# Software-pipeline rework of the smoothing and convolution stages: distance and alpha moved into the next block, last convolution of each image but the last carried into the next round

A Trainium2 kernel in raw Bass, reviewed for correctness before it was run.

## The reference

~~~python
import numpy as np
import jax
import jax.numpy as jnp
def _softmax(x, axis=-1):
    return jax.nn.softmax(x, axis=axis)
def _gelu(x):
    return jax.nn.gelu(x, approximate=True)
def _silu(x):
    return jax.nn.silu(x)
def _sigmoid(x):
    return jax.nn.sigmoid(x)
def _layernorm(x, axis=-1, eps=1e-5):
    m = jnp.mean(x, axis=axis, keepdims=True)
    v = jnp.var(x, axis=axis, keepdims=True)
    return (x - m) / jnp.sqrt(v + eps)
def _scatter_add(tgt, idx, src, axis=0):
    return tgt.at[idx].add(src)
def _segment_sum(src, seg, n):
    return jax.ops.segment_sum(src, seg, n)
kernel_name = 'mk_conv_seq_d1_conv_nchw256_db4037'
def setup_inputs(seed: int = 0):
    np.random.seed(seed)
    _w = jnp.asarray
    def _rec_inputs():
        import jax
        import jax.numpy as jnp
        _gk = jax.random.key(seed)
        x = -7.109e-05 + 0.9999 * jax.random.normal(jax.random.fold_in(_gk, 1), (16, 256, 128, 128), jnp.float32)
        return x
    x = _rec_inputs()
    def _L0_conv_setup():
        import jax, jax.numpy as jnp
        import numpy as np
        EPS = 1e-12
        NUM_CLASSES = 80
        def _l2_normalize(x, axis):
            n = jnp.sqrt(jnp.sum(x * x, axis=axis, keepdims=True))
            return x / jnp.maximum(n, EPS)
        key = jax.random.key(seed)
        k1, k2, k3, k4 = jax.random.split(key, 4)
        B, C, H, W = (16, 256, 128, 128)
        N = NUM_CLASSES
        features = jax.random.normal(k1, (B, C, H, W), dtype=jnp.float32)
        centroids = jax.random.normal(k2, (N, C), dtype=jnp.float32)
        fc_w = jax.random.normal(k3, (C, C, 1, 1), dtype=jnp.float32) * 0.02
        fc_b = jax.random.normal(k4, (C,), dtype=jnp.float32) * 0.01
        return {'features': features, 'centroids': centroids, 'fc_w': fc_w, 'fc_b': fc_b}
    _L0_conv_all = _L0_conv_setup()
    _L0_conv_in = {k: v for k, v in _L0_conv_all.items() if k in ('centroids', 'fc_w', 'fc_b', )}
    del _L0_conv_all
    return {
        "x": x,
        "L0_conv_centroids": _L0_conv_in["centroids"],
        "L0_conv_fc_w": _L0_conv_in["fc_w"],
        "L0_conv_fc_b": _L0_conv_in["fc_b"],
    }
def reference(x, L0_conv_centroids, L0_conv_fc_w, L0_conv_fc_b):
    import jax
    import jax.numpy as jnp
    def _L0_conv_ref(features, centroids, fc_w, fc_b):
        import jax, jax.numpy as jnp
        import numpy as np
        EPS = 1e-12
        NUM_CLASSES = 80
        def _l2_normalize(x, axis):
            n = jnp.sqrt(jnp.sum(x * x, axis=axis, keepdims=True))
            return x / jnp.maximum(n, EPS)
        N = centroids.shape[0]
        sim = jnp.einsum('bchw,nc->bnhw', _l2_normalize(features, axis=1), _l2_normalize(centroids, axis=1))
        idx = jnp.argmax(sim, axis=1)
        mask = jax.nn.one_hot(idx, N, axis=1, dtype=features.dtype)
        sum_x = jnp.einsum('bnhw,bchw->bnc', mask, features)
        count = jnp.sum(mask, axis=(2, 3))[:, :, None]
        cent = sum_x / jnp.maximum(count, 1.0)
        delta = jnp.einsum('bnhw,bnc->bchw', mask, cent) - features
        alpha = jnp.exp(-jnp.mean(jnp.square(delta), axis=1, keepdims=True))
        x = features + alpha * delta
        out = jnp.einsum('bchw,oc->bohw', x, fc_w[:, :, 0, 0]) + fc_b[None, :, None, None]
        return jax.nn.relu(out)
    def _gn(v, G=32, eps=1e-5):
        B_, C_, H_, W_ = v.shape
        g = v.reshape(B_, G, C_ // G, H_, W_)
        m = jnp.mean(g, axis=(2, 3, 4), keepdims=True)
        s = jnp.var(g, axis=(2, 3, 4), keepdims=True)
        return ((g - m) / jnp.sqrt(s + eps)).reshape(v.shape)
    def _ln_c(v, eps=1e-6):
        m = jnp.mean(v, axis=1, keepdims=True)
        s = jnp.var(v, axis=1, keepdims=True)
        return (v - m) / jnp.sqrt(s + eps)
    def _ln_t(v, eps=1e-5):
        m = jnp.mean(v, axis=-1, keepdims=True)
        s = jnp.var(v, axis=-1, keepdims=True)
        return (v - m) / jnp.sqrt(s + eps)
    def _to_tokens(v):
        B_, C_, H_, W_ = v.shape
        return v.reshape(B_, C_, H_ * W_).transpose(0, 2, 1)
    def _from_tokens(t, like):
        B_, C_, H_, W_ = like.shape
        return t.transpose(0, 2, 1).reshape(B_, C_, H_, W_)
    x = _L0_conv_ref(x, L0_conv_centroids, L0_conv_fc_w, L0_conv_fc_b)
    return x
_drawn_inputs = setup_inputs
def setup_inputs(seed=0):
    import zlib
    import numpy as np
    out = dict(_drawn_inputs(seed))
    spreads = {}
    factors = {}
    for name, (base, spread) in spreads.items():
        noise = np.random.default_rng([zlib.crc32(name.encode()), seed]).standard_normal(out[name].shape)
        drawn = base * np.exp(spread * noise) if base else spread * noise
        out[name] = jnp.asarray(drawn.astype(out[name].dtype))
    for name, factor in factors.items():
        out[name] = (out[name] * factor).astype(out[name].dtype)
    return out
~~~

## The kernel before

This version passed the check below.

~~~python
from contextlib import ExitStack
import concourse.bass as bass
from concourse import mybir
FP32 = mybir.dt.float32
FP32R = mybir.dt.float32r
BF16 = mybir.dt.bfloat16
I32 = mybir.dt.int32
ALU = mybir.AluOpType
ACT = mybir.ActivationFunctionType
AX_X = mybir.AxisListType.X
EPS = 1e-12
def centre_smoothing_conv_kernel(nc, x, centroids, fc_w, fc_b, out):
    B, C, H, W = x.shape
    N = centroids.shape[0]
    O = fc_w.shape[0]
    P = 128
    KC = C // P
    OC = O // P
    PIX = 512
    T = PIX // P
    BLOCKS = H * W // PIX
    U = 4
    GROUPS = BLOCKS // U
    CX = C + 2
    x_v = x.rearrange("b (k p) h w -> b p k (h w)", p=P)
    out_v = out.rearrange("b (k p) h w -> b p k (h w)", p=P)
    ctx = ExitStack()
    with ctx:
        def sb(name, shape, dt=FP32):
            return ctx.enter_context(nc.sbuf_tensor(name, shape, dt))
        def pb(name, shape, dt=FP32):
            return ctx.enter_context(nc.psum_tensor(name, shape, dt))
        def sem(name):
            return ctx.enter_context(nc.semaphore(name))
        image = sb("image", [P, BLOCKS, KC, PIX])
        stage = sb("stage", [P, U, KC, PIX])
        ranks = sb("ranks", [P, BLOCKS, T])
        x_hi = sb("x_hi", [P, 2, T, CX], FP32R)
        x_lo = sb("x_lo", [P, 2, T, C], FP32R)
        mask = sb("mask", [P, 2, T, N], FP32R)
        mask16 = sb("mask16", [P, T, N], BF16)
        tied = sb("tied", [P, T, N], BF16)
        rank = sb("rank", [P, T, N], BF16)
        order = sb("order", [P, T, N], BF16)
        best = sb("best", [P, T])
        best_rank = sb("best_rank", [P, T])
        mask_t = sb("mask_t", [N, PIX], FP32R)
        delta = sb("delta", [P, KC, PIX])
        square = sb("square", [P, KC, PIX])
        sq_sum = square[:, 0]
        alpha = square[:, 1]
        moved = sb("moved", [P, KC, PIX])
        moved_hi = sb("moved_hi", [P, KC, PIX], FP32R)
        moved_lo = sb("moved_lo", [P, KC, PIX], FP32R)
        result = sb("result", [P, 2, OC, PIX])
        centre = sb("centre", [N, C])
        centre_hi = sb("centre_hi", [N, C], FP32R)
        centre_lo = sb("centre_lo", [N, C], FP32R)
        count = sb("count", [N, 2])
        class_t = sb("class_t", [P, KC, N])
        w_hi = sb("w_hi", [P, KC, O], FP32R)
        w_lo = sb("w_lo", [P, KC, O], FP32R)
        bias = sb("bias", [P, OC])
        zeros = sb("zeros", [P, CX], FP32R)
        ones = sb("ones", [P, P])
        ident = sb("ident", [P, P])
        ident16 = sb("ident16", [P, P], BF16)
        norm = sb("norm", [N, 6])
        cent_in = centre[:, :]
        cent_sq = square[0:N, 0, 0:C]
        w_in = delta[:, :, 0:C]
        order_i = moved[:, 0, 0:T * N].bitcast(I32)
        sim_ps = pb("sim_ps", [P, T, N])
        xt_ps = [pb(f"xt_ps{n}", [P, T // 2, C]) for n in range(2)]
        sum_ps = pb("sum_ps", [N, CX])
        centre_ps = [pb(f"centre_ps{n}", [P, PIX]) for n in range(KC)]
        dist_ps = centre_ps[0]
        conv_ps = [pb(f"conv_ps{n}", [P, PIX]) for n in range(OC)]
        mt_ps = conv_ps[1][:, 0:PIX // 2].bitcast(BF16)
        s_const = sem("s_const")
        s_in = sem("s_in")
        s_setup_act = sem("s_setup_act")
        s_setup_dve = sem("s_setup_dve")
        s_setup_pe = sem("s_setup_pe")
        s_load = [sem(f"s_load{n}") for n in range(U)]
        s_copy = [sem(f"s_copy{n}") for n in range(U)]
        s_store = [sem(f"s_store{n}") for n in range(2)]
        s_sim = sem("s_sim")
        s_xt = sem("s_xt")
        s_best = sem("s_best")
        s_kept = sem("s_kept")
        s_mask = sem("s_mask")
        s_mask16 = sem("s_mask16")
        s_hi = sem("s_hi")
        s_lo = sem("s_lo")
        s_sum = sem("s_sum")
        s_cchain = sem("s_cchain")
        s_centre = sem("s_centre")
        s_mt = sem("s_mt")
        s_mtc = sem("s_mtc")
        s_cpix = sem("s_cpix")
        s_delta = sem("s_delta")
        s_square = sem("s_square")
        s_sqsum = sem("s_sqsum")
        s_dist = sem("s_dist")
        s_alpha = sem("s_alpha")
        s_scaled = sem("s_scaled")
        s_moved = sem("s_moved")
        s_moved_hi = sem("s_moved_hi")
        s_moved_lo = sem("s_moved_lo")
        s_conv = sem("s_conv")
        s_result = sem("s_result")
        block = ctx.enter_context(nc.Block())
        def rounds(eng, group, finish, begin=lambda b1: None):
            begin(0)
            group(0, None, 0, True)
            with eng.Fori(1, GROUPS) as j:
                group(0, None, j, False)
            finish(0, None)
            with eng.Fori(1, B) as b:
                begin(b)
                group(b, b - 1, 0, True)
                with eng.Fori(1, GROUPS) as j:
                    group(b, b - 1, j, False)
                finish(b, b - 1)
            group(None, B - 1, 0, True)
            with eng.Fori(1, GROUPS) as j:
                group(None, B - 1, j, False)
            finish(None, B - 1)
        def start(eng, *counters):
            for counter in counters:
                eng.sem_inc(counter, 1)
        def done(n):
            return n + 1
        def landed(n):
            return (n + 1) * 16
        def nth(b, j, u):
            return b * BLOCKS + j * U + u
        def place(j, u):
            return bass.ds(j * U + u, 1)
        @block.sync
        def _(sp):
            for counter in (*s_load, *s_copy, *s_store):
                sp.sem_inc(counter, 16)
            sp.dma_start(cent_in, centroids).then_inc(s_in, 16)
            sp.dma_start(w_in, fc_w.rearrange("(k p) c h w -> p k (c h w)", p=P)).then_inc(s_in, 16)
            sp.dma_start(bias[:, :], fc_b.rearrange("(k p) -> p k", p=P),
                         allow_slow_non_contiguous=True).then_inc(s_in, 16)
            with sp.Fori(0, B) as b:
                with sp.Fori(0, GROUPS) as j:
                    for u in range(U):
                        sp.wait_ge(s_copy[u], landed(b * GROUPS + j))
                        sp.dma_start(stage[:, u], x_v[b, :, :, bass.ds((j * U + u) * PIX, PIX)]
                                     ).then_inc(s_load[u], 16)
        @block.gpsimd
        def _(pool):
            start(pool, s_sqsum, s_moved_lo)
            nc.gpsimd.memset(ident[:, :], 0.0).then_inc(s_const, 1)
            pool.wait_ge(s_const, 1)
            nc.gpsimd.affine_select(out=ident[:, :], in_=ident[:, :], compare_op=ALU.not_equal, fill=1.0, base=0,
                                    pattern=[[-1, P]], channel_multiplier=1).then_inc(s_const, 1)
            nc.gpsimd.iota(order_i, pattern=[[0, T], [-1, N]], base=N,
                           channel_multiplier=0).then_inc(s_const, 1)
            pool.wait_ge(s_const, 3)
            nc.gpsimd.tensor_copy(ident16[:, :], ident[:, :]).then_inc(s_const, 1)
            nc.gpsimd.tensor_copy(order[:, :, :].rearrange("p t n -> p (t n)"), order_i).then_inc(s_const, 1)
            nc.gpsimd.memset(ones[:, :], 1.0).then_inc(s_const, 1)
            nc.gpsimd.memset(zeros[:, :].bitcast(FP32), 0.0).then_inc(s_const, 1)
            nc.gpsimd.memset(x_hi[:, :, :, C:CX].bitcast(FP32), 1.0).then_inc(s_const, 1)
            def rests(n):
                for k in range(KC):
                    pool.wait_ge(s_moved_hi, done(n * KC + k + 1))
                    nc.gpsimd.tensor_tensor(moved_lo[:, k], moved[:, k], moved_hi[:, k].bitcast(FP32),
                                            ALU.subtract).then_inc(s_moved_lo, 1)
            def group(b1, b2, j, first):
                for u in range(U):
                    if b2 is not None:
                        h = nth(b2, j, u)
                        if not (first and u == 0):
                            rests(h - 1)
                        pool.wait_ge(s_square, done((h + 1) * KC))
                        nc.gpsimd.tensor_tensor(sq_sum, square[:, 0], square[:, 1], ALU.add).then_inc(s_sqsum, 1)
            def finish(b1, b2):
                if b2 is not None:
                    rests(nth(b2, GROUPS, -1))
            rounds(pool, group, finish)
        @block.scalar
        def _(act):
            start(act, s_hi, s_mtc, s_square, s_alpha, s_moved_hi, s_result)
            act.wait_ge(s_in, 48)
            nc.scalar.activation(cent_sq, cent_in, ACT.Square, accum_out=norm[:, 0:1]).then_inc(s_setup_act, 1)
            act.wait_ge(s_setup_act, 1)
            nc.scalar.activation(norm[:, 1:2], norm[:, 0:1], ACT.Sqrt).then_inc(s_setup_act, 1)
            for k in range(KC):
                act.wait_ge(s_setup_pe, k + 1)
                nc.scalar.activation(w_hi[:, k, :], conv_ps[k][:, 0:O], ACT.Copy).then_inc(s_setup_act, 1)
            def upper(n, k):
                act.wait_ge(s_moved, done(n * KC + k + 1))
                nc.scalar.activation(moved_hi[:, k], moved[:, k], ACT.Copy).then_inc(s_moved_hi, 1)
            def upper_x(g, u, n):
                act.wait_ge(s_xt, done(2 * g + n + 1))
                nc.scalar.activation(x_hi[:, u % 2, 2 * n:2 * n + 2, 0:C], xt_ps[n][:, :, :], ACT.Copy).then_inc(s_hi, 1)
            def convolved(b2, j, u):
                n = nth(b2, j, u)
                slot = u % 2
                act.wait_ge(s_store[slot], landed(b2 * (BLOCKS // 2) + j * (U // 2) + u // 2))
                for m, o in enumerate(reversed(range(OC))):
                    act.wait_ge(s_conv, done(n * OC + m + 1))
                    nc.scalar.activation(result[:, slot, o], conv_ps[o][:, :], ACT.Relu,
                                         bias=bias[:, o:o + 1]).then_inc(s_result, 1)
                act.wait_ge(s_result, done((n + 1) * OC))
                act.dma_start(out_v[b2, :, :, bass.ds((j * U + u) * PIX, PIX)], result[:, slot]
                              ).then_inc(s_store[slot], 16)
            def keep(j, u):
                act.dma_start(image[:, place(j, u)].rearrange("p a k n -> p (a k n)"),
                              stage[:, u % U].rearrange("p k n -> p (k n)")).then_inc(s_copy[u % U], 16)
            def group(b1, b2, j, first):
                for u in range(U):
                    behind = not (first and u == 0)
                    if b1 is not None:
                        g = nth(b1, j, u)
                    if b2 is None:
                        upper_x(g, u, 0)
                        upper_x(g, u, 1)
                        keep(j, u)
                        continue
                    h = nth(b2, j, u)
                    act.wait_ge(s_mt, done(h + 1))
                    nc.scalar.activation(mask_t[:, :], mt_ps[0:N, :], ACT.Copy).then_inc(s_mtc, 1)
                    if behind:
                        upper(h - 1, 0)
                    if b1 is not None:
                        upper_x(g, u, 0)
                    if behind:
                        upper(h - 1, 1)
                    if b1 is not None:
                        upper_x(g, u, 1)
                        if behind:
                            keep(j, u - 1)
                    for k in range(KC):
                        act.wait_ge(s_delta, done(h * KC + k + 1))
                        nc.scalar.activation(square[:, k], delta[:, k], ACT.Square).then_inc(s_square, 1)
                    if behind:
                        convolved(b2, j, u - 1)
                    act.wait_ge(s_dist, done(h + 1))
                    nc.scalar.activation(alpha, dist_ps[:, :], ACT.Exp, scale=-1.0 / C).then_inc(s_alpha, 1)
            def finish(b1, b2):
                if b2 is not None:
                    for k in range(KC):
                        upper(nth(b2, GROUPS, -1), k)
                    if b1 is not None:
                        keep(GROUPS, -1)
                    convolved(b2, GROUPS, -1)
            rounds(act, group, finish)
            for slot in range(2):
                act.wait_ge(s_store[slot], landed(B * BLOCKS // 2))
        @block.vector
        def _(dve):
            start(dve, s_best, s_kept, s_mask, s_mask16, s_lo, s_cchain, s_centre, s_delta, s_scaled, s_moved)
            squared, root, r, s = (norm[:, n:n + 1] for n in range(4))
            steps = [0]
            def then(ins):
                steps[0] += 1
                ins.then_inc(s_setup_dve, 1)
                dve.wait_ge(s_setup_dve, steps[0])
            dve.wait_ge(s_setup_act, 2)
            then(nc.vector.tensor_scalar(root, root, EPS, None, ALU.max))
            then(nc.vector.reciprocal(r, root))
            then(nc.vector.tensor_tensor(s, squared, r, ALU.mult))
            then(nc.vector.tensor_tensor(s, s, root, ALU.add))
            then(nc.vector.tensor_scalar(s, s, 0.5, EPS, ALU.mult, ALU.max))
            then(nc.vector.reciprocal(r, s))
            then(nc.vector.tensor_scalar(cent_sq, cent_in, r, None, ALU.mult))
            dve.wait_ge(s_setup_pe, KC + 1)
            then(nc.vector.tensor_copy(class_t[:, :, :], sim_ps[:, 0:KC, :]))
            for k in range(KC):
                dve.wait_ge(s_setup_act, 3 + k)
                then(nc.vector.tensor_tensor(w_lo[:, k, :], conv_ps[k][:, 0:O], w_hi[:, k, :].bitcast(FP32),
                                             ALU.subtract))
            dve.wait_ge(s_const, 8)
            def per_class(v):
                return v.unsqueeze(2).to_broadcast([P, T, N])
            def move(n, j, u):
                dve.wait_ge(s_alpha, done(n + 1))
                for k in range(KC):
                    nc.vector.tensor_tensor(delta[:, k], delta[:, k], alpha, ALU.mult).then_inc(s_scaled, 1)
                for k in range(KC):
                    dve.wait_ge(s_scaled, done(n * KC + k + 1))
                    nc.vector.tensor_tensor(moved[:, k], image[:, place(j, u), k].rearrange("p a n -> p (a n)"),
                                            delta[:, k], ALU.add).then_inc(s_moved, 1)
            def rest_x(g, u, n):
                dve.wait_ge(s_hi, done(2 * g + n + 1))
                nc.vector.tensor_tensor(x_lo[:, u % 2, 2 * n:2 * n + 2, :], xt_ps[n][:, :, :],
                                        x_hi[:, u % 2, 2 * n:2 * n + 2, 0:C].bitcast(FP32),
                                        ALU.subtract).then_inc(s_lo, 1)
            def group(b1, b2, j, first):
                for u in range(U):
                    if b2 is not None:
                        h = nth(b2, j, u)
                        dve.wait_ge(s_kept, done(h + 1))
                        nc.vector.tensor_tensor(mask16[:, :, :], order[:, :, :],
                                                per_class(ranks[:, place(j, u)].rearrange("p a t -> p (a t)")),
                                                ALU.is_equal).then_inc(s_mask16, 1)
                        if not (first and u == 0):
                            move(h - 1, j, u - 1)
                    if b1 is not None:
                        g = nth(b1, j, u)
                        dve.wait_ge(s_sim, done(g + 1))
                        nc.vector.reduce_max(best[:, :], sim_ps[:, :, :], AX_X).then_inc(s_best, 1)
                    if b2 is not None:
                        dve.wait_ge(s_copy[u], landed(b2 * GROUPS + j + 1))
                        dve.wait_ge(s_moved, done(h * KC))
                        for k in range(KC):
                            dve.wait_ge(s_cpix, done(h * KC + k + 1))
                            nc.vector.tensor_tensor(delta[:, k], centre_ps[k][:, :],
                                                    image[:, place(j, u), k].rearrange("p a n -> p (a n)"),
                                                    ALU.subtract).then_inc(s_delta, 1)
                    if b1 is not None:
                        dve.wait_ge(s_best, done(4 * g + 1))
                        nc.vector.tensor_tensor(tied[:, :, :], sim_ps[:, :, :], per_class(best[:, :]),
                                                ALU.is_equal).then_inc(s_best, 1)
                        rest_x(g, u, 0)
                        dve.wait_ge(s_best, done(4 * g + 2))
                        nc.vector.tensor_tensor(rank[:, :, :], tied[:, :, :], order[:, :, :],
                                                ALU.mult).then_inc(s_best, 1)
                        rest_x(g, u, 1)
                        dve.wait_ge(s_best, done(4 * g + 3))
                        dve.wait_ge(s_kept, done(g))
                        nc.vector.reduce_max(best_rank[:, :], rank[:, :, :], AX_X).then_inc(s_best, 1)
                        dve.wait_ge(s_best, done(4 * g + 4))
                        nc.vector.tensor_tensor(mask[:, u % 2], order[:, :, :], per_class(best_rank[:, :]),
                                                ALU.is_equal).then_inc(s_mask, 1)
                        if b2 is not None:
                            dve.wait_ge(s_mask16, done(h + 1))
                        nc.vector.tensor_scalar(ranks[:, place(j, u)].rearrange("p a t -> p (a t)"),
                                                best_rank[:, :], 1.0, None, ALU.mult).then_inc(s_kept, 1)
            def finish(b1, b2):
                if b2 is not None:
                    move(nth(b2, GROUPS, -1), GROUPS, -1)
                if b1 is None:
                    return
                dve.wait_ge(s_sum, done((b1 + 1) * BLOCKS))
                nc.vector.tensor_scalar(count[:, 0:1], sum_ps[:, C:C + 1], 1.0, None, ALU.max).then_inc(s_cchain, 1)
                dve.wait_ge(s_cchain, done(b1 * 4 + 1))
                nc.vector.reciprocal(count[:, 1:2], count[:, 0:1]).then_inc(s_cchain, 1)
                dve.wait_ge(s_cchain, done(b1 * 4 + 2))
                nc.vector.tensor_scalar(centre[:, :], sum_ps[:, 0:C], count[:, 1:2], None,
                                        ALU.mult).then_inc(s_cchain, 1)
                dve.wait_ge(s_cchain, done(b1 * 4 + 3))
                nc.vector.tensor_copy(centre_hi[:, :], centre[:, :]).then_inc(s_cchain, 1)
                dve.wait_ge(s_cchain, done(b1 * 4 + 4))
                nc.vector.tensor_tensor(centre_lo[:, :], centre[:, :], centre_hi[:, :].bitcast(FP32),
                                        ALU.subtract).then_inc(s_centre, 1)
            rounds(dve, group, finish)
        @block.tensor
        def _(pe):
            start(pe, s_sim, s_xt, s_sum, s_mt, s_cpix, s_dist, s_conv)
            pe.wait_ge(s_in, 48)
            pe.wait_ge(s_const, 8)
            for k in range(KC):
                for o in range(OC):
                    last = nc.tensor.transpose(conv_ps[k][:, o * P:(o + 1) * P], w_in[:, o, k * P:(k + 1) * P],
                                               ident[:, :])
                last.then_inc(s_setup_pe, 1)
            pe.wait_ge(s_setup_dve, 7)
            for k in range(KC):
                last = nc.tensor.transpose(sim_ps[:, k, :], cent_sq[:, k * P:(k + 1) * P], ident[0:N, 0:N])
            last.then_inc(s_setup_pe, 1)
            pe.wait_ge(s_setup_act, 4)
            pe.wait_ge(s_setup_dve, 10)
            def convolve(n):
                pe.wait_ge(s_result, done(n * OC))
                pe.wait_ge(s_moved_hi, done((n + 1) * KC))
                for o in reversed(range(OC)):
                    for k in range(KC):
                        for w in (w_hi, w_lo):
                            nc.tensor.matmul(conv_ps[o][:, :], w[:, k, o * P:(o + 1) * P], moved_hi[:, k],
                                             start=(k == 0 and w is w_hi), stop=False)
                for o in reversed(range(OC)):
                    for k in range(KC):
                        pe.wait_ge(s_moved_lo, done(n * KC + k + 1))
                        last = nc.tensor.matmul(conv_ps[o][:, :], w_hi[:, k, o * P:(o + 1) * P], moved_lo[:, k],
                                                start=False, stop=(k == KC - 1))
                    last.then_inc(s_conv, 1)
            def add_to_sums(n, u):
                pe.wait_ge(s_mask, done(n + 1))
                pe.wait_ge(s_lo, done(2 * (n + 1)))
                for t in range(T):
                    nc.tensor.matmul(sum_ps[:, :], mask[:, u % 2, t, :], x_hi[:, u % 2, t, :], start=False,
                                     stop=False, skip_group_check=True)
                    last = nc.tensor.matmul(sum_ps[:, 0:C], mask[:, u % 2, t, :], x_lo[:, u % 2, t, :],
                                            start=False, stop=False, skip_group_check=True)
                last.then_inc(s_sum, 1)
            def group(b1, b2, j, first):
                for u in range(U):
                    behind = not (first and u == 0)
                    if b1 is not None:
                        g = nth(b1, j, u)
                        pe.wait_ge(s_load[u], landed(b1 * GROUPS + j + 1))
                        pe.wait_ge(s_mask, done(g))
                        for t in range(T):
                            for k in range(KC):
                                last = nc.tensor.matmul(sim_ps[:, t, :], stage[:, u, k, t * P:(t + 1) * P],
                                                        class_t[:, k, :], start=(k == 0), stop=(k == KC - 1))
                        last.then_inc(s_sim, 1)
                    if b2 is not None:
                        h = nth(b2, j, u)
                        pe.wait_ge(s_result, done((h - 1 if behind else h) * OC))
                        pe.wait_ge(s_mask16, done(h + 1))
                        for t in range(T):
                            last = nc.tensor.transpose(mt_ps[0:N, t * P:(t + 1) * P], mask16[:, t, :],
                                                       ident16[:, :])
                        last.then_inc(s_mt, 1)
                    if b1 is not None:
                        pe.wait_ge(s_lo, done(2 * g))
                        for t in range(T):
                            for k in range(KC):
                                last = nc.tensor.transpose(xt_ps[t // 2][:, t % 2, k * P:(k + 1) * P],
                                                           stage[:, u, k, t * P:(t + 1) * P], ident[:, :])
                            if t % 2:
                                last.then_inc(s_xt, 1)
                    if b2 is not None:
                        if not behind:
                            pe.wait_ge(s_centre, done(b2 + 1))
                        pe.wait_ge(s_mtc, done(h + 1))
                        pe.wait_ge(s_alpha, done(h))
                        for k in range(KC):
                            nc.tensor.matmul(centre_ps[k][:, :], centre_hi[:, k * P:(k + 1) * P], mask_t[:, :],
                                             start=True, stop=False)
                            nc.tensor.matmul(centre_ps[k][:, :], centre_lo[:, k * P:(k + 1) * P], mask_t[:, :],
                                             start=False, stop=True).then_inc(s_cpix, 1)
                    if b1 is not None and behind:
                        add_to_sums(g - 1, u - 1)
                    if b2 is not None:
                        if behind:
                            convolve(h - 1)
                        pe.wait_ge(s_sqsum, done(h + 1))
                        nc.tensor.matmul(dist_ps[:, :], ones[:, :], sq_sum, start=True, stop=True).then_inc(s_dist, 1)
            def finish(b1, b2):
                if b1 is not None:
                    add_to_sums(nth(b1, GROUPS, -1), -1)
                if b2 is not None:
                    convolve(nth(b2, GROUPS, -1))
            def begin(b1):
                pe.wait_ge(s_centre, done(b1))
                nc.tensor.matmul(sum_ps[:, :], zeros[:, 0:N], zeros[:, :], start=True, stop=False,
                                 skip_group_check=True)
            rounds(pe, group, finish, begin)
_INS = ["x", "L0_conv_centroids", "L0_conv_fc_w", "L0_conv_fc_b"]
def kernel(**inputs):
    import numpy as _np
    import concourse.bacc as _bacc
    from concourse import mybir as _mybir
    from concourse.bass_utils import run_bass_kernel_spmd as _run
    nc = _bacc.Bacc("TRN2", target_bir_lowering=False, num_devices=1)
    arrays, args = {}, []
    for name in _INS:
        a = _np.ascontiguousarray(inputs[name])
        arrays[f"in_{name}_dram"] = a
        args.append(nc.dram_tensor(f"in_{name}_dram", a.shape, _mybir.dt.from_np(a.dtype), kind="ExternalInput").ap())
    shape = inputs["x"].shape
    out_shape = (shape[0], inputs["L0_conv_fc_w"].shape[0], shape[2], shape[3])
    args.append(nc.dram_tensor("out_0_dram", out_shape, _mybir.dt.float32, kind="ExternalOutput").ap())
    centre_smoothing_conv_kernel(nc, *args)
    r = _run(nc, [arrays], core_ids=[0])
    return r.results[0]["out_0_dram"]
~~~

## The change

The change takes idle time out of the tensor and scalar engine streams. The distance matmul and the `Exp` that makes `alpha` move from the end of a block into the next block, between two halves of the similarity products, and the similarity bank is released as soon as its last reader is done. The final convolution of each image but the last is carried into the first block of the following round instead of being drained in `finish`. `convolve` runs k-outer so that it can start on the first half of `moved_hi`, and the `Exp` table is loaded during setup.

~~~diff
--- before.py
+++ after.py
@@ -111,23 +111,24 @@
         s_conv = sem("s_conv")
         s_result = sem("s_result")
         block = ctx.enter_context(nc.Block())
         def rounds(eng, group, finish, begin=lambda b1: None):
+            def rest_of_round(b1, b2):
+                with eng.Fori(1, GROUPS) as j:
+                    group(b1, b2, j, False, False)
+                finish(b1, b2)
             begin(0)
-            group(0, None, 0, True)
-            with eng.Fori(1, GROUPS) as j:
-                group(0, None, j, False)
-            finish(0, None)
-            with eng.Fori(1, B) as b:
+            group(0, None, 0, True, False)
+            rest_of_round(0, None)
+            begin(1)
+            group(1, 0, 0, True, False)
+            rest_of_round(1, 0)
+            with eng.Fori(2, B) as b:
                 begin(b)
-                group(b, b - 1, 0, True)
-                with eng.Fori(1, GROUPS) as j:
-                    group(b, b - 1, j, False)
-                finish(b, b - 1)
-            group(None, B - 1, 0, True)
-            with eng.Fori(1, GROUPS) as j:
-                group(None, B - 1, j, False)
-            finish(None, B - 1)
+                group(b, b - 1, 0, True, True)
+                rest_of_round(b, b - 1)
+            group(None, B - 1, 0, True, True)
+            rest_of_round(None, B - 1)
         def start(eng, *counters):
             for counter in counters:
                 eng.sem_inc(counter, 1)
         def done(n):
@@ -171,9 +172,9 @@
                 for k in range(KC):
                     pool.wait_ge(s_moved_hi, done(n * KC + k + 1))
                     nc.gpsimd.tensor_tensor(moved_lo[:, k], moved[:, k], moved_hi[:, k].bitcast(FP32),
                                             ALU.subtract).then_inc(s_moved_lo, 1)
-            def group(b1, b2, j, first):
+            def group(b1, b2, j, first, carried):
                 for u in range(U):
                     if b2 is not None:
                         h = nth(b2, j, u)
                         if not (first and u == 0):
@@ -190,14 +191,19 @@
             act.wait_ge(s_in, 48)
             nc.scalar.activation(cent_sq, cent_in, ACT.Square, accum_out=norm[:, 0:1]).then_inc(s_setup_act, 1)
             act.wait_ge(s_setup_act, 1)
             nc.scalar.activation(norm[:, 1:2], norm[:, 0:1], ACT.Sqrt).then_inc(s_setup_act, 1)
+            nc.scalar.activation(norm[:, 4:5], norm[:, 0:1], ACT.Exp, scale=-1.0)
             for k in range(KC):
                 act.wait_ge(s_setup_pe, k + 1)
                 nc.scalar.activation(w_hi[:, k, :], conv_ps[k][:, 0:O], ACT.Copy).then_inc(s_setup_act, 1)
-            def upper(n, k):
-                act.wait_ge(s_moved, done(n * KC + k + 1))
-                nc.scalar.activation(moved_hi[:, k], moved[:, k], ACT.Copy).then_inc(s_moved_hi, 1)
+            def weigh(n):
+                act.wait_ge(s_dist, done(n + 1))
+                nc.scalar.activation(alpha, dist_ps[:, :], ACT.Exp, scale=-1.0 / C).then_inc(s_alpha, 1)
+            def upper(n):
+                for k in range(KC):
+                    act.wait_ge(s_moved, done(n * KC + k + 1))
+                    nc.scalar.activation(moved_hi[:, k], moved[:, k], ACT.Copy).then_inc(s_moved_hi, 1)
             def upper_x(g, u, n):
                 act.wait_ge(s_xt, done(2 * g + n + 1))
                 nc.scalar.activation(x_hi[:, u % 2, 2 * n:2 * n + 2, 0:C], xt_ps[n][:, :, :], ACT.Copy).then_inc(s_hi, 1)
             def convolved(b2, j, u):
@@ -213,9 +219,9 @@
                               ).then_inc(s_store[slot], 16)
             def keep(j, u):
                 act.dma_start(image[:, place(j, u)].rearrange("p a k n -> p (a k n)"),
                               stage[:, u % U].rearrange("p k n -> p (k n)")).then_inc(s_copy[u % U], 16)
-            def group(b1, b2, j, first):
+            def group(b1, b2, j, first, carried):
                 for u in range(U):
                     behind = not (first and u == 0)
                     if b1 is not None:
                         g = nth(b1, j, u)
@@ -224,35 +230,34 @@
                         upper_x(g, u, 1)
                         keep(j, u)
                         continue
                     h = nth(b2, j, u)
+                    if behind:
+                        weigh(h - 1)
                     act.wait_ge(s_mt, done(h + 1))
                     nc.scalar.activation(mask_t[:, :], mt_ps[0:N, :], ACT.Copy).then_inc(s_mtc, 1)
                     if behind:
-                        upper(h - 1, 0)
+                        upper(h - 1)
                     if b1 is not None:
                         upper_x(g, u, 0)
-                    if behind:
-                        upper(h - 1, 1)
-                    if b1 is not None:
                         upper_x(g, u, 1)
                         if behind:
                             keep(j, u - 1)
+                    if carried and u == 0:
+                        convolved(b2 - 1, GROUPS, -1)
                     for k in range(KC):
                         act.wait_ge(s_delta, done(h * KC + k + 1))
                         nc.scalar.activation(square[:, k], delta[:, k], ACT.Square).then_inc(s_square, 1)
                     if behind:
                         convolved(b2, j, u - 1)
-                    act.wait_ge(s_dist, done(h + 1))
-                    nc.scalar.activation(alpha, dist_ps[:, :], ACT.Exp, scale=-1.0 / C).then_inc(s_alpha, 1)
             def finish(b1, b2):
                 if b2 is not None:
-                    for k in range(KC):
-                        upper(nth(b2, GROUPS, -1), k)
+                    weigh(nth(b2, GROUPS, -1))
+                    upper(nth(b2, GROUPS, -1))
                     if b1 is not None:
                         keep(GROUPS, -1)
-                    convolved(b2, GROUPS, -1)
             rounds(act, group, finish)
+            convolved(B - 1, GROUPS, -1)
             for slot in range(2):
                 act.wait_ge(s_store[slot], landed(B * BLOCKS // 2))
         @block.vector
         def _(dve):
@@ -292,9 +297,9 @@
                 dve.wait_ge(s_hi, done(2 * g + n + 1))
                 nc.vector.tensor_tensor(x_lo[:, u % 2, 2 * n:2 * n + 2, :], xt_ps[n][:, :, :],
                                         x_hi[:, u % 2, 2 * n:2 * n + 2, 0:C].bitcast(FP32),
                                         ALU.subtract).then_inc(s_lo, 1)
-            def group(b1, b2, j, first):
+            def group(b1, b2, j, first, carried):
                 for u in range(U):
                     if b2 is not None:
                         h = nth(b2, j, u)
                         dve.wait_ge(s_kept, done(h + 1))
@@ -369,20 +374,34 @@
             pe.wait_ge(s_setup_act, 4)
             pe.wait_ge(s_setup_dve, 10)
             def convolve(n):
                 pe.wait_ge(s_result, done(n * OC))
-                pe.wait_ge(s_moved_hi, done((n + 1) * KC))
-                for o in reversed(range(OC)):
-                    for k in range(KC):
+                for k in range(KC):
+                    pe.wait_ge(s_moved_hi, done(n * KC + k + 1))
+                    for o in reversed(range(OC)):
                         for w in (w_hi, w_lo):
                             nc.tensor.matmul(conv_ps[o][:, :], w[:, k, o * P:(o + 1) * P], moved_hi[:, k],
                                              start=(k == 0 and w is w_hi), stop=False)
-                for o in reversed(range(OC)):
-                    for k in range(KC):
-                        pe.wait_ge(s_moved_lo, done(n * KC + k + 1))
+                for k in range(KC):
+                    pe.wait_ge(s_moved_lo, done(n * KC + k + 1))
+                    for o in reversed(range(OC)):
                         last = nc.tensor.matmul(conv_ps[o][:, :], w_hi[:, k, o * P:(o + 1) * P], moved_lo[:, k],
                                                 start=False, stop=(k == KC - 1))
-                    last.then_inc(s_conv, 1)
+                        if k == KC - 1:
+                            last.then_inc(s_conv, 1)
+            def distance(n):
+                pe.wait_ge(s_sqsum, done(n + 1))
+                nc.tensor.matmul(dist_ps[:, :], ones[:, :], sq_sum, start=True, stop=True).then_inc(s_dist, 1)
+            def pick_centres(h, b2, wait_centre):
+                if wait_centre:
+                    pe.wait_ge(s_centre, done(b2 + 1))
+                pe.wait_ge(s_mtc, done(h + 1))
+                pe.wait_ge(s_alpha, done(h))
+                for k in range(KC):
+                    nc.tensor.matmul(centre_ps[k][:, :], centre_hi[:, k * P:(k + 1) * P], mask_t[:, :],
+                                     start=True, stop=False)
+                    nc.tensor.matmul(centre_ps[k][:, :], centre_lo[:, k * P:(k + 1) * P], mask_t[:, :],
+                                     start=False, stop=True).then_inc(s_cpix, 1)
             def add_to_sums(n, u):
                 pe.wait_ge(s_mask, done(n + 1))
                 pe.wait_ge(s_lo, done(2 * (n + 1)))
                 for t in range(T):
@@ -390,23 +409,33 @@
                                      stop=False, skip_group_check=True)
                     last = nc.tensor.matmul(sum_ps[:, 0:C], mask[:, u % 2, t, :], x_lo[:, u % 2, t, :],
                                             start=False, stop=False, skip_group_check=True)
                 last.then_inc(s_sum, 1)
-            def group(b1, b2, j, first):
+            def group(b1, b2, j, first, carried):
                 for u in range(U):
                     behind = not (first and u == 0)
-                    if b1 is not None:
-                        g = nth(b1, j, u)
-                        pe.wait_ge(s_load[u], landed(b1 * GROUPS + j + 1))
-                        pe.wait_ge(s_mask, done(g))
-                        for t in range(T):
+                    convolve_behind = behind or carried
+                    def products(tiles):
+                        for t in tiles:
                             for k in range(KC):
                                 last = nc.tensor.matmul(sim_ps[:, t, :], stage[:, u, k, t * P:(t + 1) * P],
                                                         class_t[:, k, :], start=(k == 0), stop=(k == KC - 1))
-                        last.then_inc(s_sim, 1)
+                        return last
+                    if b1 is not None:
+                        g = nth(b1, j, u)
+                        pe.wait_ge(s_load[u], landed(b1 * GROUPS + j + 1))
+                        if behind:
+                            pe.wait_ge(s_best, done(4 * g - 2))
+                        else:
+                            pe.wait_ge(s_mask, done(g))
+                        products(range(T // 2))
+                    if b2 is not None and behind:
+                        distance(nth(b2, j, u) - 1)
+                    if b1 is not None:
+                        products(range(T // 2, T)).then_inc(s_sim, 1)
                     if b2 is not None:
                         h = nth(b2, j, u)
-                        pe.wait_ge(s_result, done((h - 1 if behind else h) * OC))
+                        pe.wait_ge(s_result, done((h - 1 if convolve_behind else h) * OC))
                         pe.wait_ge(s_mask16, done(h + 1))
                         for t in range(T):
                             last = nc.tensor.transpose(mt_ps[0:N, t * P:(t + 1) * P], mask16[:, t, :],
                                                        ident16[:, :])
@@ -418,35 +447,27 @@
                                 last = nc.tensor.transpose(xt_ps[t // 2][:, t % 2, k * P:(k + 1) * P],
                                                            stage[:, u, k, t * P:(t + 1) * P], ident[:, :])
                             if t % 2:
                                 last.then_inc(s_xt, 1)
+                    if carried and u == 0:
+                        convolve(h - 1)
                     if b2 is not None:
-                        if not behind:
-                            pe.wait_ge(s_centre, done(b2 + 1))
-                        pe.wait_ge(s_mtc, done(h + 1))
-                        pe.wait_ge(s_alpha, done(h))
-                        for k in range(KC):
-                            nc.tensor.matmul(centre_ps[k][:, :], centre_hi[:, k * P:(k + 1) * P], mask_t[:, :],
-                                             start=True, stop=False)
-                            nc.tensor.matmul(centre_ps[k][:, :], centre_lo[:, k * P:(k + 1) * P], mask_t[:, :],
-                                             start=False, stop=True).then_inc(s_cpix, 1)
+                        pick_centres(h, b2, not behind)
                     if b1 is not None and behind:
                         add_to_sums(g - 1, u - 1)
-                    if b2 is not None:
-                        if behind:
-                            convolve(h - 1)
-                        pe.wait_ge(s_sqsum, done(h + 1))
-                        nc.tensor.matmul(dist_ps[:, :], ones[:, :], sq_sum, start=True, stop=True).then_inc(s_dist, 1)
+                    if b2 is not None and behind:
+                        convolve(h - 1)
             def finish(b1, b2):
+                if b2 is not None:
+                    distance(nth(b2, GROUPS, -1))
                 if b1 is not None:
                     add_to_sums(nth(b1, GROUPS, -1), -1)
-                if b2 is not None:
-                    convolve(nth(b2, GROUPS, -1))
             def begin(b1):
                 pe.wait_ge(s_centre, done(b1))
                 nc.tensor.matmul(sum_ps[:, :], zeros[:, 0:N], zeros[:, :], start=True, stop=False,
                                  skip_group_check=True)
             rounds(pe, group, finish, begin)
+            convolve(B * BLOCKS - 1)
 _INS = ["x", "L0_conv_centroids", "L0_conv_fc_w", "L0_conv_fc_b"]
 def kernel(**inputs):
     import numpy as _np
     import concourse.bacc as _bacc
~~~

## The check

The check is the build for the chip, then a run in the instruction-level simulator with its race detector on. The run must end, and the outputs must be finite and agree with the reference within bounds. The ways it can end:

A. it passes
B. a data race: two accesses to the same memory (SBUF, PSUM or DRAM) that nothing orders, a PSUM bank conflict among them
C. a semaphore race: a wait that different increments can meet, or an increment or clear that is not ordered with a wait and can change what the wait sees
D. deadlock or hang: instructions wait on each other for ever, whether the build finds the cycle, the simulator stops, or the run times out
E. NaN or inf turns up in an output or on the way
F. wrong values: finite, but they differ from the reference by more than the check allows
G. a read of memory that was never written or still holds another tile's data, or an access out of bounds
H. the build refuses the kernel: no space, an operand or instruction that the hardware rules do not allow, or a check of the builder such as low-precision accumulation
I. the chip stops the program with an error

## The review, before the run

Sizes: B=16, KC=OC=2, T=4, BLOCKS=32, U=4, GROUPS=8. `done(n)` is n+1 because `start` pre-increments each counter.

**Checked and found safe**

- `sim_ps`: PE now waits `s_best >= done(4 * g - 2)`. Block g-1 raises `s_best` at best, tied, rank and best_rank, and 4g-2 = 4(g-1)+2 is the tied step, the last reader of `sim_ps`. At g=0 `behind` is false and the `s_mask` wait is used, so no negative count arises.
- `dist_ps` (= `centre_ps[0]`): `distance(h-1)` waits on `s_sqsum`. That follows `s_square`, then `s_delta`, so DVE has read both centre banks. `pick_centres(h)` waits `s_alpha >= done(h)`, so ACT has read the distance.
- `square`/`alpha`: squares of h wait on `s_delta`, and DVE issues delta only after `s_moved >= done(h*KC)`, so the alpha reads are over. `weigh(h-1)` precedes the squares on ACT and waited on `s_dist`, so PE has read `sq_sum`.
- `moved`, `moved_hi`, `moved_lo`: `upper(h)` comes after `convolved(h-1)`, which waited for both `s_conv` increments. The next `move` waits for `s_alpha`, which follows both `upper` and Pool's `rests` of the earlier block.
- `s_conv` order: k-outer still finishes o=1 and then o=0, matching ACT's reversed loop. The two accumulation groups lie in different banks.
- Carried `convolved(b2 - 1, GROUPS, -1)`: block (b2-1)*32+31, slot 1, store count (b2-1)*16+15. These are right, and the tail after `rounds` handles block 511.
- `keep` still follows `upper(h-1)` and `upper_x`, so `image` and `stage` are free.
- `norm[:, 4:5]` is an unused column. Its input is ordered by `s_setup_act >= 1`, and exp of a large negative number is finite.
- Deadlock: `finish` runs `distance` on PE, `weigh` on ACT, `move` on DVE, then sums and centres. No cycle was found there or in the steady state.

**Least trusted: the carried convolution against `mt_ps`**

`mt_ps = conv_ps[1][:, 0:PIX // 2].bitcast(BF16)` shares a bank with the second convolution output. PE writes it with the mask transposes, and ACT reads it in `nc.scalar.activation(mask_t[:, :], mt_ps[0:N, :], ACT.Copy).then_inc(s_mtc, 1)`. The next `convolve` overwrites the bank.

In a normal block, `pick_centres(h)` runs first. Its `pe.wait_ge(s_mtc, done(h + 1))` protects the bank before `convolve(h - 1)`. In the carried block the order is mask transposes, x transposes, `convolve(h - 1)`, then `pick_centres`. The `s_mtc` wait therefore comes after the overwrite.

The waits inside the carried `convolve` do not replace it. Take b=2, h=32, n=31:

- `s_result >= done(62)` is met by `convolved(30)`, which ACT ran in the previous round.
- `s_moved_hi >= done(63)` and `done(64)` are met by `upper(31)` in ACT's `finish`, before ACT reaches the mask copy of block 32.
- `s_moved_lo` is met by Pool's `rests(31)` in its `finish`.
- `s_lo >= done(2 * g)` before the x transposes concerns block g-1 only.

No wait on PE between the transposes and the convolution follows ACT's copy of block 32. The first convolution matmul is o=1 with `start=True`, so it hits exactly `conv_ps[1]`.

In rounds b=2 to 15, eight x transposes sit between and may hide it in time, but they give no ordering. In the last round `b1` is None, so the convolution follows the transposes at once. ACT has only just been released by `s_mt`, and the copy would overlap the write. The PSUM page of the Trainium skill says a TensorE write and a ScalarE access in one bank and quadrant must be guarded by a semaphore.

The race detector should report an unordered PE write and ACT read. Without a detector, `mask_t` could be corrupted for the first block of the last image. Waiting on `s_mtc >= done(h + 1)` before the carried `convolve` would close it.

Chances: A 4%, B 88%, C 2%, D 2%, E 1%, F 2%, G 0.5%, H 0.5%, I 0%.

Forecast: B

## The result

The version failed with a data race.

~~~text
PsumBankConflict: PSUM bank conflict (core 0): Activation READ(conv_ps1) and the earlier PE WRITE(conv_ps1) both use PSUM bank 7, partitions 0-31, and nothing orders them: the earlier instruction is PE instruction #2236 and engine Activation is only synchronized with PE instructions through #2217. Two engines may not access one 2048-byte PSUM bank within the same 32-partition quadrant at the same time, reads included and whether or not their bytes overlap (here partitions 0-127 on PE and 0-79 on Activation): the bank is one single-ported RAM per partition and the hardware does not arbitrate. On trn2 the NEFF runs to completion and NRT reports TRAINIUM_NC_ERROR_TYPE_PSUM_COLLISION (NRT_EXEC_COMPLETED_WITH_ERR, code 1004), a colliding read can return corrupted data and a colliding Activation or DVE write is mostly dropped; measured for every pairing of a PE write, an Activation read or write and a DVE read or write in one block, clean across quadrants and across banks. Order the two with a semaphore wait, or put them on different banks. (neuron-cc's scheduler fences such pairs, in a pass concourse does not run; Tile serializes the accesses to each PSUM bank.)
Prior Instruction I-4387 :  PE Matmult wait:S[s_moved_lo]>=R[PE_tmp_4376] out=[dt.float32@conv_ps1_set:[[512, 128], [1, 512]]] in=[dt.float32r@moved_lo_set+512:[[1024, 128], [1, 512]], dt.float32r@w_hi_set+384:[[512, 128], [1, 128]]] start_tensor_calc=False stop_tensor_calc=True tile_size=(128, 128) tile_position=(0, 0)  update:S[s_conv]++1
Current Instruction I-982 : ACT Activation wait:S[s_mt]>=R[Activation_tmp_979] out=[dt.float32r@mask_t_set:[[512, 80], [1, 512]]] in=[dt.bfloat16@conv_ps1_set:[[1024, 80], [1, 512]], 0, 1, 0] func=ActivationFunctionType.Copy  update:S[s_mtc]++1
~~~

## The repair

A later version passed the same check. Against the failing version:

~~~diff
--- before.py
+++ after.py
@@ -449,6 +449,7 @@
                             if t % 2:
                                 last.then_inc(s_xt, 1)
                     if carried and u == 0:
+                        pe.wait_ge(s_mtc, done(h + 1))
                         convolve(h - 1)
                     if b2 is not None:
                         pick_centres(h, b2, not behind)
~~~

## Why

**The shared bank.** `mt_ps = conv_ps[1][:, 0:PIX // 2].bitcast(BF16)` places the transposed mask in the bank of the second convolution output. For block h, PE writes it with the mask transposes and signals `s_mt`. ACT copies it to `mask_t` and signals `s_mtc`. Until that copy is done, no convolution may write `conv_ps[1]`.

**What the change broke.** In an ordinary block, `pick_centres` waits `pe.wait_ge(s_mtc, done(h + 1))` before `convolve(h - 1)` runs, and that wait also guards the bank. The old code drained the last convolution of an image in `finish`, ahead of the next mask transposes. The new branch

`if carried and u == 0:` / `convolve(h - 1)`

stands after the mask transposes and before `pick_centres`. The only wait on `s_mtc` for this block therefore comes after the overwrite.

**Why no other wait helps.** Take the first carried block: b=2, j=0, u=0, so h=32 and the convolution is of n=31.
- `s_result >= done(62)` is met by `convolved` of block 30 in the previous round.
- `s_moved_hi` up to `done(64)` is met by `upper(31)` in ACT's `finish`, ahead of the mask copy of block 32 in ACT's stream.
- `s_moved_lo` up to `done(64)` is met by Pool's `rests(31)`, which depends on that same `upper(31)`.

All of ACT's progress that PE knows of lies before the copy. The latest that ACT knows of PE at the copy comes from `s_mt`.

**The tool's numbers.** Counting only matmuls and transposes on PE:
- Setup issues 6.
- Round 0 issues 1 + 32·16 + 32·8 = 769, which makes 775.
- Round 1 issues 1 + 32·24 + 32 distances + 256 sums + 31·12 convolution matmuls = 1429, which makes 2204.
- Round b=2 issues one `begin` matmul (2205), eight products (2213) and four mask transposes, ending at 2217.

"Synchronized with PE instructions through #2217" is thus the last mask transpose of block 32, the one that raises `s_mt`. The eight x transposes are 2218–2225 and the eight `moved_hi` matmuls are 2226–2233. The `moved_lo` matmuls start at 2234, and #2236 is k=1, o=1.

The printed operands agree. `w_hi_set+384` is k=1, o=1, `moved_lo_set+512` is k=1, and the instruction updates `s_conv`. It is the last write to `conv_ps[1]` in the carried `convolve(31)`. The ACT instruction is the mask copy, on N=80 partitions (0-79).

**The repair.** The one added line, `pe.wait_ge(s_mtc, done(h + 1))` before the carried `convolve(h - 1)`, makes PE wait for ACT's copy of this very block. This is a cure, because it adds the missing edge from the reader to the next writer. It covers the last round too, where `b1` is None and the same branch runs.

It closes no cycle. ACT's copy needs only `s_mt`, which PE raised earlier, and ACT reaches its carried `convolved` only after that copy. The later wait in `pick_centres` stays necessary for ordinary blocks and is redundant in the carried one. The rest of the change (split products, moved distance, k-outer convolution, early `Exp`) is untouched by the repair.

**Not settled.** The report shows that PE's write was recorded before ACT's read. It does not show whether the two overlapped in simulated time, or whether `mask_t` took wrong bits. The run stopped at this first conflict, so the later carried blocks of the failing version are not run.

## On a chip

Yes, it can do harm: the PSUM page of the Trainium skill says a TensorE write and a ScalarE read at once in one bank and quadrant raise `PSUM_COLLISION` (status 1004), and the read can return wrong data. By the code, if the convolution instead lands wholly before the copy, `mask_t` receives convolution sums read as bf16 in place of the mask. Which of these a chip would show depends on timing, and no chip run is shown.

## The review in hindsight

The forecast was right. The deciding step compared the order in an ordinary block with the order in the carried one: "The `s_mtc` wait therefore comes after the overwrite." The review then took each remaining wait for b=2, h=32, n=31 and showed that none of them depends on ACT's mask copy. That is the block in the report.

One real flaw is the weight given to the last round. The review says that in rounds b=2 to 15 eight x transposes "may hide it in time", and it names only "the first block of the last image" as open to corruption. The run recorded the PE write ahead of the ACT read already in the first carried block, where PE issues those eight transposes before the write. The first block of every carried round was exposed.

The review also pointed at the first o=1 matmul, while the tool named the last write to the bank in the same `convolve`. Both are unordered for the same reason.

## What to carry to other kernels

When a stage is moved in one engine's stream, list every access to its memory that it now passes, and every wait that it runs behind at its other places, including waits that belong to a neighbouring stage and guard it only by position. For PSUM, do this per bank rather than per tensor name, since a bitcast view such as `mt_ps` makes two stages share one bank. Work the waits of the first trip through the new path with real numbers, and ask whether any of them is raised after the last read of the bank. Independent instructions placed between the two accesses do not order them.
